# A change to a kernel

A Trainium2 kernel in raw Bass. Each change is traced through the code before it is run; then its result is given, and at the end why.

## The inputs

From the reference program:

~~~python
kernel_name = 'mk_macaron_d1_jaxref_r8_cac156'
_drawn_inputs = setup_inputs
def setup_inputs(seed: int=0):
    np.random.seed(seed)
    _w = jnp.asarray
    def _L0_attn_setup():
        import jax, jax.numpy as jnp
        import numpy as np
        B, M, D, H, K, V = (4, 256, 128, 16, 64, 64)
        key = jax.random.key(seed)
        ks = jax.random.split(key, 5)
        return {'x': jax.random.normal(ks[0], (B, M, D), dtype=jnp.float32), 'P_q': jax.random.normal(ks[1], (H, D, K), dtype=jnp.float32) * 0.02, 'P_k': jax.random.normal(ks[2], (H, D, K), dtype=jnp.float32) * 0.02, 'P_v': jax.random.normal(ks[3], (H, D, V), dtype=jnp.float32) * 0.02, 'P_o': jax.random.normal(ks[4], (H, D, V), dtype=jnp.float32) * 0.02}
    _L0_attn_in = _L0_attn_setup()
    def _L0_ffn_setup():
        import jax, jax.numpy as jnp
        import numpy as np
        B, S, H = (2, 256, 128)
        E, F, K = (64, 64, 8)
        G, TG = (8, 4)
        SCALE = 2.5
        F_SH = 64
        def _gate(x, gate_w, gate_bias):
            scores = jax.nn.sigmoid(x @ gate_w.T)
            sc = scores + gate_bias[None, :]
            T = x.shape[0]
            group_scores = jax.lax.top_k(sc.reshape(T, G, E // G), 2)[0].sum(-1)
            _, gidx = jax.lax.top_k(group_scores, TG)
            gmask = jnp.zeros((T, G), sc.dtype).at[jnp.arange(T)[:, None], gidx].set(1.0)
            smask = jnp.repeat(gmask, E // G, axis=1)
            masked = jnp.where(smask > 0, sc, -jnp.inf)
            _, tidx = jax.lax.top_k(masked, K)
            tw = jnp.take_along_axis(scores, tidx, axis=1)
            tw = tw / (tw.sum(-1, keepdims=True) + 1e-20)
            return (tidx, tw * SCALE)
        key = jax.random.key(seed)
        ks = jax.random.split(key, 9)
        def w(k, shape, fan_in):
            return jax.random.normal(k, shape, jnp.float32) / np.float32(np.sqrt(fan_in))
        return {'hidden_states': jax.random.normal(ks[0], (B, S, H), jnp.float32), 'gate_w': w(ks[1], (E, H), H), 'gate_bias': jax.random.normal(ks[2], (E,), jnp.float32) * 0.01, 'We_gate': w(ks[3], (E, H, F), H), 'We_up': w(ks[4], (E, H, F), H), 'We_down': w(ks[5], (E, F, H), F), 'Ws_gate': w(ks[6], (H, F_SH), H), 'Ws_up': w(ks[7], (H, F_SH), H), 'Ws_down': w(ks[8], (F_SH, H), F_SH)}
    _L0_ffn_in = _L0_ffn_setup()
    _d = {'L0_attn_x': _L0_attn_in['x'], 'L0_attn_P_q': _L0_attn_in['P_q'], 'L0_attn_P_k': _L0_attn_in['P_k'], 'L0_attn_P_v': _L0_attn_in['P_v'], 'L0_attn_P_o': _L0_attn_in['P_o'], 'L0_ffn_gate_w': _L0_ffn_in['gate_w'], 'L0_ffn_gate_bias': _L0_ffn_in['gate_bias'], 'L0_ffn_We_gate': _L0_ffn_in['We_gate'], 'L0_ffn_We_up': _L0_ffn_in['We_up'], 'L0_ffn_We_down': _L0_ffn_in['We_down'], 'L0_ffn_Ws_gate': _L0_ffn_in['Ws_gate'], 'L0_ffn_Ws_up': _L0_ffn_in['Ws_up'], 'L0_ffn_Ws_down': _L0_ffn_in['Ws_down']}
    _x0 = _d['L0_attn_x']
    _d['L0_attn_x'] = jax.random.normal(jax.random.fold_in(jax.random.key(seed), 1), (16, 256, 128), dtype=_x0.dtype)
    del _x0
    return _d
def setup_inputs(seed=0):
    import zlib
    import numpy as np
    out = dict(_drawn_inputs(seed))
    spreads = {}
    factors = {'L0_attn_P_q': 6.67, 'L0_attn_P_k': 8.0}
    for name, (base, spread) in spreads.items():
        noise = np.random.default_rng([zlib.crc32(name.encode()), seed]).standard_normal(out[name].shape)
        drawn = base * np.exp(spread * noise) if base else spread * noise
        out[name] = jnp.asarray(drawn.astype(out[name].dtype))
    for name, factor in factors.items():
        out[name] = (out[name] * factor).astype(out[name].dtype)
    return out
~~~

## The kernel

This version passes the check below. Parts that the changes do not touch are left out, as marked.

~~~python
from contextlib import ExitStack
import concourse.bass as bass
from concourse import mybir
F32 = mybir.dt.float32
F32R = mybir.dt.float32r
BF16 = mybir.dt.bfloat16
ALU = mybir.AluOpType
ACT = mybir.ActivationFunctionType
AX_X = mybir.AxisListType.X
P = 128
D = 128
E = 64
F = 64
NG = 8
TOPK_GROUPS = 4
PAIRS = E // 2
SLOTS = PAIRS + 1
H = 16
HD = 64
SEQ = 256
CT = 4
CHUNK = CT * P
SCALE = 2.5
LN_EPS = 1e-5
OFF = -3.0e38
TAKEN = -3.3e38
MASKED = -1.0e30
LEAD_F = 6
LEAD_A = 3
def setup(nc, w, x, x_all, dr, psum):
    SW = 1024
    with ExitStack() as ctx:
        def sb(name, shape, dt=F32):
            return ctx.enter_context(nc.sbuf_tensor(name, shape, dt))
        def sem(name):
            return ctx.enter_context(nc.semaphore(name))
        NST = 6
# ... lines 38 to 73 left out
        def _(sp):
            for n, (_, _, src, shape) in enumerate(pieces):
                if n >= NST:
                    sp.wait_ge(lo_split, n - NST + 1)
                dst = staged(n)
                if len(shape) == 3:
                    dst = dst.rearrange("p (a b) -> p a b", b=shape[2])
                sp.dma_start(dst, src).then_inc(landed[n % NST], 16)
        @block.gpsimd
        def _(pool):
            nc.gpsimd.memset(w["ident"][:, :], 0.0).then_inc(const_step, 1)
            nc.gpsimd.memset(mask_raw[:, :, :], 0.0).then_inc(const_step, 1)
            pool.wait_ge(const_step, 2)
            nc.gpsimd.affine_select(out=w["ident"][:, :], in_=w["ident"][:, :], compare_op=ALU.not_equal,
                                    fill=1.0, base=0, pattern=[[-1, P]], channel_multiplier=1).then_inc(ident_ready, 1)
            nc.gpsimd.affine_select(out=mask_raw[:, :, :], in_=mask_raw[:, :, :], compare_op=ALU.is_ge,
                                    fill=MASKED, base=0, pattern=[[0, 2], [-1, P]],
                                    channel_multiplier=1).then_inc(ident_ready, 1)
            nc.gpsimd.memset(w["earlier"][:, :], 1.0).then_inc(const_step, 1)
            pool.wait_ge(const_step, 3)
            earlier = w["earlier"][:, :].rearrange("p (g h) -> p g h", h=NG)
            nc.gpsimd.affine_select(out=earlier, in_=earlier, compare_op=ALU.is_gt, fill=0.0, base=0,
                                    pattern=[[1, NG], [-1, NG]], channel_multiplier=0).then_inc(const_step, 1)
            nc.gpsimd.memset(w["minus_half"][:, :], -0.5).then_inc(const_step, 1)
            nc.gpsimd.memset(w["eps"][:, :], LN_EPS).then_inc(const_step, 1)
            for kind in ("gw_hi", "gw_lo"):
                nc.gpsimd.memset(w[kind][:, E:P].bitcast(F32), 0.0).then_inc(const_step, 1)
            for kind in ("wg_hi", "wg_lo", "wu_hi", "wu_lo"):
                nc.gpsimd.memset(w[kind][:, PAIRS * P + F:SLOTS * P].bitcast(F32), 0.0).then_inc(const_step, 1)
            for j in range(4):
                n = SW // P
                v = sel_raw[:, :].rearrange("p (n t c) -> p n t c", t=2, c=F)
                if j >= 1:
                    pool.wait_ge(sel_copied, j)
                nc.gpsimd.memset(sel_raw[:, :], 0.0).then_inc(sel_step, 1)
                for half in range(2):
                    pool.wait_ge(sel_step, 3 * j + half + 1)
                    nc.gpsimd.affine_select(out=v, in_=v, compare_op=ALU.not_equal, fill=1.0,
                                            base=-(half * E + 2 * j * n), pattern=[[-2, n], [-1, 2], [0, F]],
                                            channel_multiplier=1).then_inc(sel_step, 1)
        @block.scalar
        def _(act):
            act.dma_start(x_all[:, 0:CT, :], x[:, 0:CT, :]).then_inc(x_landed, 16)
            act.dma_start(gw_raw[:, :], dr["gw"]).then_inc(small_landed, 16)
            act.dma_start(w["bias"][:, :], dr["gb"]).then_inc(small_landed, 16)
            act.dma_start(po_raw[:, :].rearrange("d (h v) -> d h v", v=HD),
                          dr["po"].rearrange("h d v -> d h v")).then_inc(small_landed, 16)
            act.dma_start(x_all[:, CT:, :], x[:, CT:, :]).then_inc(x_landed, 16)
            act.wait_ge(ident_ready, 2)
            nc.scalar.copy(w["mask"][:, :], mask_raw[:, :, :].rearrange("p a b -> p (a b)"))
            nc.scalar.copy(w["ident_b"][:, :], w["ident"][:, :])
            act.wait_ge(turned, 1)
            nc.scalar.copy(w["gw_hi"][:, 0:E], psum[2][:, 0:E]).then_inc(gw_hi, 1)
            for j in range(4):
                act.wait_ge(sel_step, 3 * j + 3)
                nc.scalar.copy(w["sel"][:, j * SW:(j + 1) * SW], sel_raw[:, :]).then_inc(sel_copied, 1)
            for n, (hi, _, _, _) in enumerate(pieces):
                act.wait_ge(landed[n % NST], 16 * (n // NST + 1))
                nc.scalar.copy(hi, staged(n)).then_inc(hi_split, 1)
            act.wait_ge(x_landed, 32)
        @block.vector
        def _(dve):
            for kind in ("wd_hi", "wd_lo"):
                nc.vector.memset(w[kind][F:P, PAIRS * P:SLOTS * P].bitcast(F32), 0.0)
            dve.wait_ge(gw_hi, 1)
            nc.vector.tensor_tensor(w["gw_lo"][:, 0:E], psum[2][:, 0:E], w["gw_hi"][:, 0:E].bitcast(F32),
                                    ALU.subtract)
            for b in range(2):
                dve.wait_ge(turned, b + 2)
                nc.vector.tensor_copy(w["po"][:, 4 * b * P:4 * (b + 1) * P], psum[b][:, :])
            for n, (hi, lo, _, _) in enumerate(pieces):
                dve.wait_ge(hi_split, n + 1)
                nc.vector.tensor_tensor(lo, staged(n), hi.bitcast(F32), ALU.subtract).then_inc(lo_split, 1)
        @block.tensor
        def _(pe):
            pe.wait_ge(ident_ready, 1)
            pe.wait_ge(small_landed, 48)
            nc.tensor.transpose(psum[2][:, 0:E], gw_raw[:, :], w["ident"][0:E, 0:E]).then_inc(turned, 1)
            for b in range(2):
                for j in range(4):
                    mm = nc.tensor.transpose(psum[b][:, j * P:(j + 1) * P],
                                             po_raw[:, (4 * b + j) * P:(4 * b + j + 1) * P], w["ident"][:, :])
                mm.then_inc(turned, 1)
def ffn(nc, tag, w, x_all, psum, out):
    NC = x_all.shape[1] // CT
    gate_bank, up_bank, mix_bank = psum[0:2], psum[2:4], psum[4:6]
    acc, misc = psum[6], psum[7]
    with ExitStack() as ctx:
        def sb(name, shape, dt=F32):
            return ctx.enter_context(nc.sbuf_tensor(tag + name, shape, dt))
        def sem(name):
            return ctx.enter_context(nc.semaphore(tag + name))
        xn = sb("xn", [P, CT, D])
# ... lines 167 to 171 left out
        xT_hi = sb("xT_hi", [P, 2 * CHUNK], F32R)
        xT_lo = sb("xT_lo", [P, 2 * CHUNK], F32R)
# ... lines 174 to 177 left out
        yT = sb("yT", [P, CHUNK])
# ... lines 179 to 192 left out
        yT_done, y_turned, x_updated = sem("yT_done"), sem("y_turned"), sem("x_updated")
        ln_step, rstd_step, xn_turned = sem("ln_step"), sem("rstd_step"), sem("xn_turned")
        xT_hi_done, xT_lo_done = sem("xT_hi_done"), sem("xT_lo_done")
        logits_done, score_done, route_step = sem("logits_done"), sem("score_done"), sem("route_step")
        mix_turned, mixT_done, stored = sem("mix_turned"), sem("mixT_done"), sem("stored")
        LN_STEPS = 3
        ROUTE_STEPS = 27
        ROUTE_FROM = 16
        def place(c, q):
            return (c, q) if q < SLOTS else (c + 1, q - SLOTS)
        def tiles(c):
            return slice(c * CT, (c + 1) * CT) if isinstance(c, int) else bass.ds(c * CT, CT)
# ... lines 205 to 219 left out
        def _(pe):
            def turn_xn(n):
                pe.wait_ge(ln_step, LN_STEPS * n + 3)
                for j in range(CT):
                    mm = nc.tensor.transpose(misc[:, j * P:(j + 1) * P], xn[:, j, :], w["ident"][:, :])
                mm.then_inc(xn_turned, 1)
            def logits(n):
                pe.wait_ge(xT_lo_done, n + 1)
                for a, (wk, xt) in enumerate((("gw_hi", xT_hi), ("gw_lo", xT_hi), ("gw_hi", xT_lo))):
                    mm = nc.tensor.matmul(misc[:, :], w[wk][:, :], xt[:, half(n, CHUNK)],
                                          start=(a == 0), stop=(a == 2))
                mm.then_inc(logits_done, 1)
            def turn_logits(n):
                pe.wait_ge(score_done, 2 * n + 1)
                for j in range(CT):
                    mm = nc.tensor.transpose(misc[:, j * P:(j + 1) * P], yT[:, j * P:(j + 1) * P], w["ident"][:, :])
                mm.then_inc(logits_done, 1)
            def turn_mix(n):
                pe.wait_ge(route_step, ROUTE_STEPS * (n + 1))
                pe.wait_ge(score_done, 2 * n + 2)
                for j in range(CT):
                    mm = nc.tensor.transpose(misc[:, j * P:(j + 1) * P],
                                             mix[:, j, :, :].rearrange("p a b -> p (a b)"), w["ident"][:, :])
                mm.then_inc(mix_turned, 1)
            def three(bank, kind, p, rhs_hi, rhs_lo, start=True, stop=True):
                hi, lo = w[kind + "_hi"][:, p * P:(p + 1) * P], w[kind + "_lo"][:, p * P:(p + 1) * P]
                nc.tensor.matmul(bank[:, :], hi, rhs_hi, start=start, stop=False)
# ... lines 247 to 286 left out
            def turn_y(c, last):
                pe.wait_ge(yT_done, c + 1)
                pe.wait_ge(mixT_done, c + 1 if last else c + 2)
                for j in range(CT):
                    mm = nc.tensor.transpose(misc[:, j * P:(j + 1) * P], yT[:, j * P:(j + 1) * P], w["ident"][:, :])
                mm.then_inc(y_turned, 1)
            def slot(c, q, last):
                if q < SLOTS or not last:
                    up(*place(c, q))
                if 3 <= q < SLOTS + 3 or (q >= SLOTS + 3 and not last):
                    down(*place(c, q - 3))
                if not last and q >= LEAD_F:
                    if q == 10:
                        turn_xn(c + 1)
                    if q == 12:
                        logits(c + 1)
                    if q == 14:
                        turn_logits(c + 1)
                    if q == 31:
                        turn_mix(c + 1)
                if q == SLOTS + 4:
                    turn_y(c, last)
# ... lines 309 to 314 left out
        def _(act):
            def xT_high(n):
                act.wait_ge(xn_turned, n + 1)
                nc.scalar.copy(xT_hi[:, half(n, CHUNK)], misc[:, :]).then_inc(xT_hi_done, 1)
            def sigmoid(n):
                act.wait_ge(logits_done, 2 * n + 1)
                nc.scalar.activation(yT[:, :], misc[:, :], ACT.Sigmoid).then_inc(score_done, 1)
            def copy_score(n):
                act.wait_ge(logits_done, 2 * n + 2)
                if not (isinstance(n, int) and n == 0):
                    act.wait_ge(route_step, ROUTE_STEPS * n)
                nc.scalar.copy(score[:, :].rearrange("p (t e) -> p t e", e=E),
                               misc[:, :].rearrange("p (t n) -> p t n", n=P)[:, :, 0:E]).then_inc(score_done, 1)
            def copy_mixT(n):
                act.wait_ge(mix_turned, n + 1)
                nc.scalar.copy(mixT[:, half(n, CHUNK)], misc[:, :]).then_inc(mixT_done, 1)
            def silu(c, p):
                act.wait_ge(gate_done, SLOTS * c + p + 1)
                if p >= 3 or not (isinstance(c, int) and c == 0):
                    act.wait_ge(hid_lo_done, SLOTS * c + p - 2)
                bank = mix_bank[0] if p == PAIRS else gate_bank[p % 2]
                nc.scalar.activation(hid[:, p % 3, :], bank[:, :], ACT.Silu).then_inc(silu_done, 1)
            def high(c, p):
                if p == PAIRS:
                    act.wait_ge(gated, SLOTS * (c + 1))
                else:
                    act.wait_ge(weighted, PAIRS * c + p + 1)
                if p >= 3 or not (isinstance(c, int) and c == 0):
                    act.wait_ge(down_done, SLOTS * c + p - 2)
                nc.scalar.copy(hid_hi[:, p % 3, :], hid[:, p % 3, :]).then_inc(hid_hi_done, 1)
            def copy_y(c):
                act.wait_ge(down_done, SLOTS * (c + 1))
                nc.scalar.mul(yT[:, :], acc[:, :], 0.5).then_inc(yT_done, 1)
            def slot(c, q, last):
                if q == SLOTS + 3:
                    copy_y(c)
                if q < SLOTS or not last:
                    silu(*place(c, q))
                if 1 <= q < SLOTS + 1 or (q >= SLOTS + 1 and not last):
                    high(*place(c, q - 1))
                if not last and q >= LEAD_F:
                    if q == 10:
                        xT_high(c + 1)
                    if q == 12:
                        sigmoid(c + 1)
                    if q == 14:
                        copy_score(c + 1)
                    if q == 31:
                        copy_mixT(c + 1)
            xT_high(0)
            sigmoid(0)
            copy_score(0)
            copy_mixT(0)
            run(act, slot)
        @block.vector
        def _(dve):
# ... lines 371 to 394 left out
            def xT_low(n):
                dve.wait_ge(xT_hi_done, n + 1)
                nc.vector.tensor_tensor(xT_lo[:, half(n, CHUNK)], misc[:, :],
                                        xT_hi[:, half(n, CHUNK)].bitcast(F32), ALU.subtract).then_inc(xT_lo_done, 1)
            def route(n, i):
                tt, V = nc.vector.tensor_tensor, nc.vector
# ... lines 401 to 445 left out
                elif i == 13:
                    ins = V.tensor_scalar(drop[:, :], keep[:, :], -OFF, OFF, ALU.mult, ALU.add)
                elif i == 14:
                    ins = tt(v8(kept), v8(biased), by_group(keep), ALU.mult)
                elif i == 15:
                    ins = tt(v8(kept), v8(kept), by_group(drop), ALU.add)
                elif i == 16:
                    V.memset(hold[:, :], 0.0)
                    for j in range(CT):
                        ins = V.max(top8[:, j, :], kept[:, j * E:(j + 1) * E])
                elif i == 17:
                    V.memset(hold[:, :], 0.0)
                    for j in range(CT):
                        ins = V.match_replace(chosen[:, j * E:(j + 1) * E], top8[:, j, :],
                                              kept[:, j * E:(j + 1) * E], TAKEN)
                elif i == 18:
                    ins = tt(chosen[:, :], chosen[:, :], kept[:, :], ALU.not_equal)
                elif i == 19:
                    ins = tt(chosen[:, :], chosen[:, :], score[:, :], ALU.mult)
                elif i == 20:
                    ins = V.tensor_reduce(total[:, :], ties, AX_X, ALU.add)
                elif i == 21:
                    ins = V.tensor_scalar(total[:, :], total[:, :], 1e-20, None, ALU.add)
                elif i == 22:
                    ins = V.reciprocal(inv[:, :], total[:, :])
                elif i == 23:
                    ins = V.tensor_scalar(inv[:, :], inv[:, :], SCALE, None, ALU.mult)
                elif i == 24:
                    ins = tt(ties, ties, inv[:, :].rearrange("p (t a) -> p t a", a=1).to_broadcast([P, CT, E]), ALU.mult)
                elif i == 25:
                    ins = V.tensor_copy(mix[:, :, 0, :].bitcast(F32R), ties)
                elif i == 26:
                    ins = tt(mix[:, :, 1, :], ties, mix[:, :, 0, :], ALU.subtract)
                else:
                    return
                ins.then_inc(route_step, 1)
            def gated_product(c, p):
                dve.wait_ge(silu_done, SLOTS * c + p + 1)
                dve.wait_ge(up_done, SLOTS * c + p + 1)
                bank = mix_bank[1] if p == PAIRS else up_bank[p % 2]
                nc.vector.tensor_tensor(hid[:, p % 3, :], bank[:, :], hid[:, p % 3, :], ALU.mult).then_inc(gated, 1)
            def weighted_product(c, p):
                dve.wait_ge(gated, SLOTS * c + p + 1)
# ... lines 489 to 491 left out
            def update_x(c):
                dve.wait_ge(y_turned, c + 1)
                t = x_all[:, tiles(c), :].rearrange("p t d -> p (t d)")
                nc.vector.tensor_tensor(t, misc[:, :], t, ALU.add).then_inc(x_updated, 1)
            def slot(c, q, last):
                routing = not last and ROUTE_FROM <= q <= ROUTE_FROM + ROUTE_STEPS // 2
                if q < SLOTS or not last:
                    n, p = place(c, q)
                    gated_product(n, p)
                    if routing:
                        route(c + 1, 2 * (q - ROUTE_FROM))
                    if p < PAIRS:
                        weighted_product(n, p)
                    if routing:
                        route(c + 1, 2 * (q - ROUTE_FROM) + 1)
                if not last and q >= LEAD_F:
                    if q == 7:
                        ln_moments(c + 1)
                    if q == 8:
                        ln_apply(c + 1)
                    if q == 10:
                        xT_low(c + 1)
                if q == SLOTS + 4:
                    update_x(c)
# ... lines 516 to 522 left out
        def _(pool):
            def rstd_of(n):
                pool.wait_ge(ln_step, LN_STEPS * n + 2)
                nc.gpsimd.tensor_tensor(veps[:, :], moments[:, :, 1], w["eps"][:, 0:veps.shape[1]], ALU.add).then_inc(rstd_step, 1)
                pool.wait_ge(rstd_step, 2 * n + 1)
                if not (isinstance(n, int) and n == 0):
                    pool.wait_ge(ln_step, LN_STEPS * n)
                nc.gpsimd.tensor_tensor(rstd[:, :], veps[:, :], w["minus_half"][:, :], ALU.pow).then_inc(rstd_step, 1)
            def low(c, p):
                pool.wait_ge(hid_hi_done, SLOTS * c + p + 1)
                nc.gpsimd.tensor_tensor(hid_lo[:, p % 3, :], hid[:, p % 3, :],
                                        hid_hi[:, p % 3, :].bitcast(F32), ALU.subtract).then_inc(hid_lo_done, 1)
            def slot(c, q, last):
                if q < SLOTS or not last:
                    low(*place(c, q))
                if not last and q == 7:
                    rstd_of(c + 1)
            rstd_of(0)
            run(pool, slot)
        if out is not None:
            @block.sync
            def _(sp):
                with sp.Fori(0, NC) as c:
                    sp.wait_ge(x_updated, c + 1)
                    sp.dma_start(out[:, tiles(c), :], x_all[:, tiles(c), :]).then_inc(stored, 16)
                sp.wait_ge(stored, 16 * NC)
def attention(nc, w, x_all, psum):
    TB = SEQ // P
    NB = x_all.shape[1] // TB
    QUADS = H // 4
    STEPS = 2 * QUADS
    NPB = P + SEQ
    scores_late, scores_early = psum[0:2], psum[2]
    turn_bank = psum[3:5]
    o_bank, proj_bank, acc = psum[5], psum[6], psum[7]
    with ExitStack() as ctx:
        def sb(name, shape, dt=F32):
            return ctx.enter_context(nc.sbuf_tensor("a_" + name, shape, dt))
        def sem(name):
            return ctx.enter_context(nc.semaphore("a_" + name))
        xn = sb("xn", [P, TB, D])
        stats, moments = sb("stats", [P, TB, 6]), sb("moments", [P, TB, 2])
        veps, rstd = sb("veps", [P, TB]), sb("rstd", [P, TB])
        hold = sb("hold", [P, 1])
        xT_hi = sb("xT_hi", [P, 2, SEQ], F32R)
        xT_lo = sb("xT_lo", [P, 2, SEQ], F32R)
        qT = sb("qT", [P, 2, 2, SEQ])
        kZ = sb("kZ", [P, 2, 2, 2, SEQ])
        v = sb("v", [P, 2, TB, 4 * HD])
        prob = sb("prob", [P, 2, 4 * NPB])
        probT = sb("probT", [P, 4 * NPB])
        oT = sb("oT", [P, 2, 2, SEQ])
        yT = sb("yT", [P, SEQ])
        top, bias = sb("top", [P, 2, 2, 2, 2]), sb("bias", [P, 2, 2, 2, 2])
        mass, inv = sb("mass", [P, 2, 2, 2, 2]), sb("inv", [P, 2, 2, 2, 2])
        zeroed = sem("zeroed")
        ln_step, rstd_step, xn_turned = sem("ln_step"), sem("rstd_step"), sem("xn_turned")
        xT_hi_done, xT_lo_done = sem("xT_hi_done"), sem("xT_lo_done")
        proj_done, proj_read = sem("proj_done"), sem("proj_read")
        scores_done, top_step, bias_done = sem("scores_done"), sem("top_step"), sem("bias_done")
        exp_done, inv_done, normed = sem("exp_done"), sem("inv_done"), sem("normed")
        prob_turned, probT_done = sem("prob_turned"), sem("probT_done")
        o_done, oT_done, out_done = sem("o_done"), sem("oT_done"), sem("out_done")
        yT_done, y_turned, x_updated = sem("yT_done"), sem("y_turned"), sem("x_updated")
        LN_STEPS = 3
        def at(c, k):
            return STEPS * c + k, 2 * c + k // QUADS
        def tiles(b):
            return slice(b * TB, (b + 1) * TB) if isinstance(b, int) else bass.ds(b * TB, TB)
        def run(engine, engine_slot):
            for k in range(LEAD_A):
# ... lines 594 to 596 left out
                    engine_slot(c, k, False)
            for k in range(LEAD_A, STEPS + LEAD_A):
                engine_slot(NB // 2 - 1, k, True)
        block = ctx.enter_context(nc.Block())
        @block.tensor
        def _(pe):
            def turn_xn(c, k):
                s, b = at(c, k)
                pe.wait_ge(ln_step, LN_STEPS * (b + 1) + 3)
                pe.wait_ge(proj_read, 3 * s + 3)
                turn_xn_tiles()
            def turn_xn_tiles():
                for j in range(TB):
                    mm = nc.tensor.transpose(proj_bank[:, j * P:(j + 1) * P], xn[:, j, :], w["ident"][:, :])
                mm.then_inc(xn_turned, 1)
            def project_qk(c, k, a, last):
                s, b = at(c, k)
                side, quad = k // QUADS % 2, k % QUADS
                xh, xl = xT_hi[:, side, :], xT_lo[:, side, :]
                if a == 0 and quad == 0:
                    pe.wait_ge(xT_lo_done, b + 1)
                if a == 0 and quad == 2 and k >= LEAD_A:
                    pe.wait_ge(x_updated, b)
                if a == 0 and quad == 3 and not (last and k == STEPS - 1):
                    pe.wait_ge(xT_lo_done, b + 2)
                pe.wait_ge(proj_read, 3 * s + a)
                kind = ("pq", "pk")[a]
                for pair in range(2):
                    cols = slice((2 * quad + pair) * P, (2 * quad + pair + 1) * P)
                    o = proj_bank[:, pair * SEQ:(pair + 1) * SEQ]
                    hi, lo = w[kind + "_hi"][:, cols], w[kind + "_lo"][:, cols]
                    nc.tensor.matmul(o, hi, xh, start=True, stop=False)
                    nc.tensor.matmul(o, lo, xh, start=False, stop=False)
                    mm = nc.tensor.matmul(o, hi, xl, start=False, stop=True)
                mm.then_inc(proj_done, 1)
            def project_v(c, k):
                s, _ = at(c, k)
                side, quad = k // QUADS % 2, k % QUADS
                xh, xl = xT_hi[:, side, :], xT_lo[:, side, :]
                pe.wait_ge(proj_read, 3 * s + 2)
                cols = slice(quad * 4 * HD, (quad + 1) * 4 * HD)
                hi, lo = w["pv_hi"][:, cols], w["pv_lo"][:, cols]
                for j in range(TB):
                    o = proj_bank[:, j * SEQ:(j + 1) * SEQ]
                    t = slice(j * P, (j + 1) * P)
                    nc.tensor.matmul(o, xh[:, t], hi, start=True, stop=False)
                    nc.tensor.matmul(o, xh[:, t], lo, start=False, stop=False)
                    mm = nc.tensor.matmul(o, xl[:, t], hi, start=False, stop=True)
                mm.then_inc(proj_done, 1)
            def scores(c, k):
                s, _ = at(c, k)
                i = k % 2
                pe.wait_ge(proj_read, 3 * s + 2)
                pe.wait_ge(exp_done, 2 * s)
                for pair in range(2):
                    early = scores_early[:, pair * SEQ:(pair + 1) * SEQ]
                    nc.tensor.matmul(early, qT[:, i, pair, 0:P], kZ[:, i, pair, :, 0:P], start=True, stop=False)
                    nc.tensor.matmul(early, w["ident_b"][:, :], w["mask"][:, :], start=False, stop=True)
                for pair in range(2):
                    late = scores_late[pair]
                    nc.tensor.matmul(late[:, :], qT[:, i, pair, P:SEQ], kZ[:, i, pair, :, :], start=True, stop=False)
                    nc.tensor.matmul(late[:, :].rearrange("p (h n) -> p h n", h=2)[:, :, P:SEQ], w["ident_b"][:, :],
                                     w["mask"][:, :], start=False, stop=True).then_inc(scores_done, 1)
            def turn_prob(c, k, g):
                s, _ = at(c, k)
                pe.wait_ge(normed, 2 * s + (1 if g == 0 else 2))
                if not (isinstance(c, int) and c == 0 and 3 * k + g < 2):
                    pe.wait_ge(probT_done, 3 * s + g - 1)
                bank = turn_bank[(3 * k + g) % 2]
                for j in range(4):
                    n = 4 * g + j
                    mm = nc.tensor.transpose(bank[:, j * P:(j + 1) * P], prob[:, k % 2, n * P:(n + 1) * P],
                                             w["ident"][:, :])
                mm.then_inc(prob_turned, 1)
            def weigh_values(c, k):
                s, _ = at(c, k)
                i = k % 2
                pe.wait_ge(proj_read, 3 * s + 3)
                pe.wait_ge(oT_done, s)
                for pair in range(2):
                    pe.wait_ge(probT_done, 3 * s + 2 + pair)
                    for kb in range(2):
                        for h in range(2):
                            hh = 2 * pair + h
                            cols = slice(hh * NPB + kb * SEQ, hh * NPB + (SEQ if kb == 0 else NPB))
                            mm = nc.tensor.matmul(o_bank[h * HD:(h + 1) * HD, pair * SEQ + kb * P:(pair + 1) * SEQ],
                                                  v[:, i, kb, hh * HD:(hh + 1) * HD], probT[:, cols],
                                                  start=(kb == 0), stop=(kb == 1))
                mm.then_inc(o_done, 1)
            def output(c, k):
                s, b = at(c, k)
                quad = k % QUADS
                pe.wait_ge(oT_done, s + 1)
                if quad == 0:
                    pe.wait_ge(yT_done, b)
                for pair in range(2):
                    n = 2 * quad + pair
                    mm = nc.tensor.matmul(acc[:, 0:SEQ], w["po"][:, n * P:(n + 1) * P],
                                          oT[:, k % 2, pair, :], start=(n == 0), stop=(n == 2 * QUADS - 1))
                mm.then_inc(out_done, 1)
            def turn_y(c, k, live):
                s, b = at(c, k)
                pe.wait_ge(yT_done, b)
                if live:
                    pe.wait_ge(proj_read, 3 * s + 3)
                for j in range(TB):
                    mm = nc.tensor.transpose(proj_bank[:, j * P:(j + 1) * P], yT[:, j * P:(j + 1) * P],
                                             w["ident"][:, :])
                mm.then_inc(y_turned, 1)
            def slot(c, k, last):
                live = k < STEPS or not last
                soft = k >= 1 and (k - 1 < STEPS or not last)
                if live:
                    project_qk(c, k, 0, last)
                if k >= 2 and (k - 2 < STEPS or not last):
                    output(c, k - 2)
                if live:
                    project_qk(c, k, 1, last)
                if soft:
                    turn_prob(c, k - 1, 0)
                if live:
                    project_v(c, k)
                if soft:
                    turn_prob(c, k - 1, 1)
                    turn_prob(c, k - 1, 2)
                if k % QUADS == 1 and k >= LEAD_A:
                    turn_y(c, k, live)
                if k % QUADS == 2 and not last:
                    turn_xn(c, k)
                if live:
                    scores(c, k)
                if soft:
                    weigh_values(c, k - 1)
            pe.wait_ge(ln_step, LN_STEPS)
            turn_xn_tiles()
            run(pe, slot)
        @block.scalar
        def _(act):
            def xT_high(n, side):
                act.wait_ge(xn_turned, n + 1)
                nc.scalar.copy(xT_hi[:, side, :], proj_bank[:, 0:SEQ]).then_inc(xT_hi_done, 1)
            def exps(c, k):
                s, _ = at(c, k)
                i = k % 2
                if not (isinstance(c, int) and c == 0 and k < 2):
                    act.wait_ge(prob_turned, 3 * s - 3)
                for pair in range(2):
                    act.wait_ge(bias_done, 2 * s + pair + 1)
                    early = scores_early[:, pair * SEQ:(pair + 1) * SEQ]
                    for h in range(2):
                        o = (2 * pair + h) * NPB
                        nc.scalar.activation(prob[:, i, o:o + P], early[:, h * P:(h + 1) * P], ACT.Exp,
                                             bias=bias[:, i, pair, 0, h:h + 1], scale=HD ** -0.5,
                                             accum_out=mass[:, i, pair, 0, h:h + 1])
                        e = nc.scalar.activation(prob[:, i, o + P:o + NPB],
                                                 scores_late[pair][:, h * SEQ:(h + 1) * SEQ], ACT.Exp,
                                                 bias=bias[:, i, pair, 1, h:h + 1], scale=HD ** -0.5,
                                                 accum_out=mass[:, i, pair, 1, h:h + 1])
                    e.then_inc(exp_done, 1)
            def copy_k(c, k):
                s, _ = at(c, k)
                if not (isinstance(c, int) and c == 0 and k < 2):
                    act.wait_ge(scores_done, 2 * s - 2)
                act.wait_ge(proj_done, 3 * s + 2)
                for h in range(2):
                    rows = slice(h * HD, (h + 1) * HD)
                    cp = nc.scalar.copy(kZ[rows, k % 2, :, h, :], proj_bank[rows, :].rearrange("p (a n) -> p a n", a=2))
                cp.then_inc(proj_read, 1)
            def copy_probT(c, k):
                s, _ = at(c, k)
                for g in range(3):
                    act.wait_ge(prob_turned, 3 * s + g + 1)
                    if g == 0:
                        act.wait_ge(o_done, s)
                    nc.scalar.copy(probT[:, g * 4 * P:(g + 1) * 4 * P],
                                   turn_bank[(3 * k + g) % 2][:, :]).then_inc(probT_done, 1)
            def copy_y(c, k):
                _, b = at(c, k)
                act.wait_ge(out_done, QUADS * b)
                nc.scalar.copy(yT[:, :], acc[:, 0:SEQ]).then_inc(yT_done, 1)
            def slot(c, k, last):
                soft = k >= 1 and (k - 1 < STEPS or not last)
                if soft:
                    exps(c, k - 1)
                if k < STEPS or not last:
                    copy_k(c, k)
                if k % QUADS == 1 and k >= LEAD_A:
                    copy_y(c, k)
                if soft:
                    copy_probT(c, k - 1)
                if k % QUADS == 2 and not last:
                    xT_high(at(c, k)[1] + 1, (k // QUADS + 1) % 2)
            xT_high(0, 0)
            run(act, slot)
        @block.vector
        def _(dve):
            def ln_moments(n):
                if not (isinstance(n, int) and n == 0):
                    dve.wait_ge(rstd_step, 2 * n)
                for j in range(TB):
                    i = nc.vector.bn_stats(stats[:, j, :], x_all[:, tiles(n), :][:, j, :])
                i.then_inc(ln_step, 1)
                dve.wait_ge(ln_step, LN_STEPS * n + 1)
                nc.vector.memset(hold[:, :], 0.0)
                for j in range(TB):
                    i = nc.vector.bn_aggr(moments[:, j, :], stats[:, j, :])
                i.then_inc(ln_step, 1)
            def ln_apply(n):
                dve.wait_ge(rstd_step, 2 * n + 2)
                dve.wait_ge(xn_turned, n)
                for j in range(TB):
                    i = nc.vector.tensor_scalar(xn[:, j, :], x_all[:, tiles(n), :][:, j, :], moments[:, j, 0:1],
                                                rstd[:, j:j + 1], ALU.subtract, ALU.mult)
                i.then_inc(ln_step, 1)
            def xT_low(n, side):
                dve.wait_ge(xT_hi_done, n + 1)
                nc.vector.tensor_tensor(xT_lo[:, side, :], proj_bank[:, 0:SEQ], xT_hi[:, side, :].bitcast(F32),
                                        ALU.subtract).then_inc(xT_lo_done, 1)
            def copy_q(c, k):
                s, _ = at(c, k)
                if not (isinstance(c, int) and c == 0 and k < 2):
                    dve.wait_ge(scores_done, 2 * s - 2)
                dve.wait_ge(proj_done, 3 * s + 1)
                nc.vector.tensor_copy(qT[:, k % 2, :, :], proj_bank[:, :].rearrange("p (a n) -> p a n", a=2))\
                    .then_inc(proj_read, 1)
            def copy_v(c, k):
                s, _ = at(c, k)
                if not (isinstance(c, int) and c == 0 and k < 2):
                    dve.wait_ge(o_done, s - 1)
                dve.wait_ge(proj_done, 3 * s + 3)
                nc.vector.tensor_copy(v[:, k % 2, :, :], proj_bank[:, :].rearrange("p (a n) -> p a n", a=TB))\
                    .then_inc(proj_read, 1)
            def normalise(c, k, pair):
                s, _ = at(c, k)
                i = k % 2
                dve.wait_ge(exp_done, 2 * s + pair + 1)
                nc.vector.reciprocal(inv[:, i, pair, :, :], mass[:, i, pair, :, :]).then_inc(inv_done, 1)
                dve.wait_ge(inv_done, 2 * s + pair + 1)
                for h in range(2):
                    o = (2 * pair + h) * NPB
                    for late, (a, b) in enumerate(((o, o + P), (o + P, o + NPB))):
                        m = nc.vector.tensor_scalar(prob[:, i, a:b], prob[:, i, a:b],
                                                    inv[:, i, pair, late, h:h + 1], None, ALU.mult)
                m.then_inc(normed, 1)
            def copy_o(c, k):
                s, _ = at(c, k)
                if not (isinstance(c, int) and c == 0 and k < 2):
                    dve.wait_ge(out_done, s - 1)
                dve.wait_ge(o_done, s + 1)
                nc.vector.tensor_copy(oT[:, k % 2, :, :], o_bank[:, :].rearrange("p (a n) -> p a n", a=2))\
                    .then_inc(oT_done, 1)
            def maxima(c, k):
# ... lines 849 to 855 left out
                    late = scores_late[pair][:, :].rearrange("p (h n) -> p h n", h=2)
                    nc.vector.tensor_reduce(top[:, i, pair, 1, :], late, AX_X, ALU.max).then_inc(top_step, 1)
                    dve.wait_ge(top_step, 2 * s + pair + 1)
                    nc.vector.tensor_scalar(bias[:, i, pair, :, :], top[:, i, pair, :, :], -HD ** -0.5, None,
                                            ALU.mult).then_inc(bias_done, 1)
            def update_x(c, k):
                _, b = at(c, k)
                dve.wait_ge(y_turned, b)
                t = x_all[:, tiles(b - 1), :].rearrange("p t d -> p (t d)")
                nc.vector.tensor_tensor(t, proj_bank[:, 0:SEQ], t, ALU.add).then_inc(x_updated, 1)
            def slot(c, k, last):
                live = k < STEPS or not last
                soft = k >= 1 and (k - 1 < STEPS or not last)
                b = at(c, k)[1]
                if k >= 2 and (k - 2 < STEPS or not last):
                    copy_o(c, k - 2)
                if live:
                    copy_q(c, k)
                if soft:
                    normalise(c, k - 1, 0)
                    normalise(c, k - 1, 1)
                if k % QUADS == 1 and not last:
                    ln_moments(b + 1)
                if live:
                    copy_v(c, k)
                if k % QUADS == 1 and k >= LEAD_A:
                    update_x(c, k)
                if k % QUADS == 2 and not last:
                    xT_low(b + 1, (k // QUADS + 1) % 2)
                if live:
                    maxima(c, k)
                if k % QUADS == 1 and not last:
                    ln_apply(b + 1)
            for i in range(2):
                for h in range(2):
                    rows = slice((1 - h) * HD, (2 - h) * HD)
                    nc.vector.memset(kZ[rows, i, :, h, :], 0.0)
            ln_moments(0)
            ln_apply(0)
# ... lines 895 to 897 left out
        def _(pool):
            def rstd_of(n):
                pool.wait_ge(ln_step, LN_STEPS * n + 2)
                nc.gpsimd.tensor_tensor(veps[:, :], moments[:, :, 1], w["eps"][:, 0:veps.shape[1]], ALU.add).then_inc(rstd_step, 1)
                pool.wait_ge(rstd_step, 2 * n + 1)
                nc.gpsimd.tensor_tensor(rstd[:, :], veps[:, :], w["minus_half"][:, 0:TB], ALU.pow)\
                    .then_inc(rstd_step, 1)
            rstd_of(0)
            with pool.Fori(1, NB) as n:
                rstd_of(n)
def macaron(nc, x, P_q, P_k, P_v, P_o, gate_w, gate_bias, We_gate, We_up, We_down, Ws_gate, Ws_up, Ws_down, out):
    B, M, _ = x.shape
# ... lines 910 to 915 left out
    with ExitStack() as ctx:
        def sb(name, shape, dt=F32):
            return ctx.enter_context(nc.sbuf_tensor(name, shape, dt))
# ... lines 919 to 929 left out
        w["bias"] = sb("gate_bias", [P, E])
        w["ident"] = sb("ident", [P, P])
        w["ident_b"] = sb("ident_b", [P, P], BF16)
        w["mask"] = sb("mask", [P, 2 * P], BF16)
# ... lines 934 to 936 left out
        psum = [ctx.enter_context(nc.psum_tensor(f"bank{i}", [P, 512], F32)) for i in range(8)]
        setup(nc, w, x_v, x_all, dr, psum)
        ffn(nc, "f1_", w, x_all, psum, None)
        attention(nc, w, x_all, psum)
        ffn(nc, "f2_", w, x_all, psum, out_v)
_INS = ["L0_attn_x", "L0_attn_P_q", "L0_attn_P_k", "L0_attn_P_v", "L0_attn_P_o", "L0_ffn_gate_w", "L0_ffn_gate_bias",
        "L0_ffn_We_gate", "L0_ffn_We_up", "L0_ffn_We_down", "L0_ffn_Ws_gate", "L0_ffn_Ws_up", "L0_ffn_Ws_down"]
def kernel(**inputs):
# ... lines 945 to 950 left out
    for name in _INS:
        a = _np.ascontiguousarray(inputs[name])
        arrays[f"in_{name}"] = a
        args.append(nc.dram_tensor(f"in_{name}", a.shape, _mybir.dt.from_np(a.dtype), kind="ExternalInput").ap())
    x = arrays["in_L0_attn_x"]
    out = nc.dram_tensor("out_0", x.shape, _mybir.dt.from_np(x.dtype), kind="ExternalOutput").ap()
# ... lines 957 to 960 left out
~~~

## The check

Each version is built for the chip and then run in the instruction-level simulator with its race detector on. The run must end, and the outputs must be finite and agree with the reference within bounds. A version can fail by a data race, a semaphore race, a deadlock, NaN or inf, wrong values, a read of memory that it has not written, or a refusal by the build. The simulator fills memory that was never written with NaN and refuses most reads of bytes that still belong to an earlier tile. The race detector takes semaphore waits and drains, with what follows from them, as order. Queue order serves between TensorE's matmuls and transposes, except in the row-tile case below; on another engine it does not order a compute instruction's write after an earlier compute instruction's read, whatever the distance. It also counts as data races, when nothing orders them, two engines on one PSUM bank and 32-partition quadrant, reads included; two matmuls from different row tiles of one tiling mode into one bank and quadrant; and two Pool instructions in which different Q7 cores both read or both write the same 16 partitions, the cores being counted from each operand's start partition. A wait on an engine's compute instruction covers its earlier compute instructions. Most reads of SBUF or PSUM bytes last written under another tensor's name are refused, padding included.

## Change 1, to the kernel above

~~~diff
--- before.py
+++ after.py
@@ -553,8 +553,11 @@
     STEPS = 2 * QUADS
     NPB = P + SEQ
     scores_late, scores_early = psum[0:2], psum[2]
-    turn_bank = psum[3:5]
-    o_bank, proj_bank, acc = psum[5], psum[6], psum[7]
+    ring = psum[3:6]
+    q_bank = v_bank = ring[0]
+    k_bank = ring[1]
+    turn_bank = (ring[2], ring[1], ring[2])
+    o_bank, acc = psum[6], psum[7]
     with ExitStack() as ctx:
         def sb(name, shape, dt=F32):
             return ctx.enter_context(nc.sbuf_tensor("a_" + name, shape, dt))
@@ -607,7 +610,7 @@
                 turn_xn_tiles()
             def turn_xn_tiles():
                 for j in range(TB):
-                    mm = nc.tensor.transpose(proj_bank[:, j * P:(j + 1) * P], xn[:, j, :], w["ident"][:, :])
+                    mm = nc.tensor.transpose(v_bank[:, j * P:(j + 1) * P], xn[:, j, :], w["ident"][:, :])
                 mm.then_inc(xn_turned, 1)
             def project_qk(c, k, a, last):
                 s, b = at(c, k)
@@ -619,11 +622,14 @@
                     pe.wait_ge(x_updated, b)
                 if a == 0 and quad == 3 and not (last and k == STEPS - 1):
                     pe.wait_ge(xT_lo_done, b + 2)
-                pe.wait_ge(proj_read, 3 * s + a)
+                if a == 0:
+                    pe.wait_ge(proj_read, 3 * s)
+                elif not (isinstance(c, int) and c == 0 and k < 2):
+                    pe.wait_ge(probT_done, 3 * s - 4)
                 kind = ("pq", "pk")[a]
                 for pair in range(2):
                     cols = slice((2 * quad + pair) * P, (2 * quad + pair + 1) * P)
-                    o = proj_bank[:, pair * SEQ:(pair + 1) * SEQ]
+                    o = (q_bank, k_bank)[a][:, pair * SEQ:(pair + 1) * SEQ]
                     hi, lo = w[kind + "_hi"][:, cols], w[kind + "_lo"][:, cols]
                     nc.tensor.matmul(o, hi, xh, start=True, stop=False)
                     nc.tensor.matmul(o, lo, xh, start=False, stop=False)
@@ -633,11 +639,11 @@
                 s, _ = at(c, k)
                 side, quad = k // QUADS % 2, k % QUADS
                 xh, xl = xT_hi[:, side, :], xT_lo[:, side, :]
-                pe.wait_ge(proj_read, 3 * s + 2)
+                pe.wait_ge(proj_read, 3 * s + 1)
                 cols = slice(quad * 4 * HD, (quad + 1) * 4 * HD)
                 hi, lo = w["pv_hi"][:, cols], w["pv_lo"][:, cols]
                 for j in range(TB):
-                    o = proj_bank[:, j * SEQ:(j + 1) * SEQ]
+                    o = v_bank[:, j * SEQ:(j + 1) * SEQ]
                     t = slice(j * P, (j + 1) * P)
                     nc.tensor.matmul(o, xh[:, t], hi, start=True, stop=False)
                     nc.tensor.matmul(o, xh[:, t], lo, start=False, stop=False)
@@ -657,12 +663,16 @@
                     nc.tensor.matmul(late[:, :], qT[:, i, pair, P:SEQ], kZ[:, i, pair, :, :], start=True, stop=False)
                     nc.tensor.matmul(late[:, :].rearrange("p (h n) -> p h n", h=2)[:, :, P:SEQ], w["ident_b"][:, :],
                                      w["mask"][:, :], start=False, stop=True).then_inc(scores_done, 1)
-            def turn_prob(c, k, g):
+            def turn_prob(c, k, g, live):
                 s, _ = at(c, k)
                 pe.wait_ge(normed, 2 * s + (1 if g == 0 else 2))
-                if not (isinstance(c, int) and c == 0 and 3 * k + g < 2):
-                    pe.wait_ge(probT_done, 3 * s + g - 1)
-                bank = turn_bank[(3 * k + g) % 2]
+                if g == 1 and live:
+                    pe.wait_ge(proj_read, 3 * s + 5)
+                elif g == 2:
+                    pe.wait_ge(probT_done, 3 * s + 1)
+                elif not (isinstance(c, int) and c == 0 and k == 0):
+                    pe.wait_ge(probT_done, 3 * s - g)
+                bank = turn_bank[g]
                 for j in range(4):
                     n = 4 * g + j
                     mm = nc.tensor.transpose(bank[:, j * P:(j + 1) * P], prob[:, k % 2, n * P:(n + 1) * P],
@@ -700,7 +710,7 @@
                 if live:
                     pe.wait_ge(proj_read, 3 * s + 3)
                 for j in range(TB):
-                    mm = nc.tensor.transpose(proj_bank[:, j * P:(j + 1) * P], yT[:, j * P:(j + 1) * P],
+                    mm = nc.tensor.transpose(v_bank[:, j * P:(j + 1) * P], yT[:, j * P:(j + 1) * P],
                                              w["ident"][:, :])
                 mm.then_inc(y_turned, 1)
             def slot(c, k, last):
@@ -708,17 +718,16 @@
                 soft = k >= 1 and (k - 1 < STEPS or not last)
                 if live:
                     project_qk(c, k, 0, last)
+                    project_qk(c, k, 1, last)
                 if k >= 2 and (k - 2 < STEPS or not last):
                     output(c, k - 2)
-                if live:
-                    project_qk(c, k, 1, last)
                 if soft:
-                    turn_prob(c, k - 1, 0)
+                    turn_prob(c, k - 1, 0, live)
                 if live:
                     project_v(c, k)
                 if soft:
-                    turn_prob(c, k - 1, 1)
-                    turn_prob(c, k - 1, 2)
+                    turn_prob(c, k - 1, 1, live)
+                    turn_prob(c, k - 1, 2, live)
                 if k % QUADS == 1 and k >= LEAD_A:
                     turn_y(c, k, live)
                 if k % QUADS == 2 and not last:
@@ -734,7 +743,7 @@
         def _(act):
             def xT_high(n, side):
                 act.wait_ge(xn_turned, n + 1)
-                nc.scalar.copy(xT_hi[:, side, :], proj_bank[:, 0:SEQ]).then_inc(xT_hi_done, 1)
+                nc.scalar.copy(xT_hi[:, side, :], v_bank[:, 0:SEQ]).then_inc(xT_hi_done, 1)
             def exps(c, k):
                 s, _ = at(c, k)
                 i = k % 2
@@ -760,7 +769,7 @@
                 act.wait_ge(proj_done, 3 * s + 2)
                 for h in range(2):
                     rows = slice(h * HD, (h + 1) * HD)
-                    cp = nc.scalar.copy(kZ[rows, k % 2, :, h, :], proj_bank[rows, :].rearrange("p (a n) -> p a n", a=2))
+                    cp = nc.scalar.copy(kZ[rows, k % 2, :, h, :], k_bank[rows, :].rearrange("p (a n) -> p a n", a=2))
                 cp.then_inc(proj_read, 1)
             def copy_probT(c, k):
                 s, _ = at(c, k)
@@ -769,7 +778,7 @@
                     if g == 0:
                         act.wait_ge(o_done, s)
                     nc.scalar.copy(probT[:, g * 4 * P:(g + 1) * 4 * P],
-                                   turn_bank[(3 * k + g) % 2][:, :]).then_inc(probT_done, 1)
+                                   turn_bank[g][:, :]).then_inc(probT_done, 1)
             def copy_y(c, k):
                 _, b = at(c, k)
                 act.wait_ge(out_done, QUADS * b)
@@ -810,21 +819,21 @@
                 i.then_inc(ln_step, 1)
             def xT_low(n, side):
                 dve.wait_ge(xT_hi_done, n + 1)
-                nc.vector.tensor_tensor(xT_lo[:, side, :], proj_bank[:, 0:SEQ], xT_hi[:, side, :].bitcast(F32),
+                nc.vector.tensor_tensor(xT_lo[:, side, :], v_bank[:, 0:SEQ], xT_hi[:, side, :].bitcast(F32),
                                         ALU.subtract).then_inc(xT_lo_done, 1)
             def copy_q(c, k):
                 s, _ = at(c, k)
                 if not (isinstance(c, int) and c == 0 and k < 2):
                     dve.wait_ge(scores_done, 2 * s - 2)
                 dve.wait_ge(proj_done, 3 * s + 1)
-                nc.vector.tensor_copy(qT[:, k % 2, :, :], proj_bank[:, :].rearrange("p (a n) -> p a n", a=2))\
+                nc.vector.tensor_copy(qT[:, k % 2, :, :], q_bank[:, :].rearrange("p (a n) -> p a n", a=2))\
                     .then_inc(proj_read, 1)
             def copy_v(c, k):
                 s, _ = at(c, k)
                 if not (isinstance(c, int) and c == 0 and k < 2):
                     dve.wait_ge(o_done, s - 1)
                 dve.wait_ge(proj_done, 3 * s + 3)
-                nc.vector.tensor_copy(v[:, k % 2, :, :], proj_bank[:, :].rearrange("p (a n) -> p a n", a=TB))\
+                nc.vector.tensor_copy(v[:, k % 2, :, :], v_bank[:, :].rearrange("p (a n) -> p a n", a=TB))\
                     .then_inc(proj_read, 1)
             def normalise(c, k, pair):
                 s, _ = at(c, k)
@@ -862,7 +871,7 @@
                 _, b = at(c, k)
                 dve.wait_ge(y_turned, b)
                 t = x_all[:, tiles(b - 1), :].rearrange("p t d -> p (t d)")
-                nc.vector.tensor_tensor(t, proj_bank[:, 0:SEQ], t, ALU.add).then_inc(x_updated, 1)
+                nc.vector.tensor_tensor(t, v_bank[:, 0:SEQ], t, ALU.add).then_inc(x_updated, 1)
             def slot(c, k, last):
                 live = k < STEPS or not last
                 soft = k >= 1 and (k - 1 < STEPS or not last)
~~~

### Trace

1. Hunks in order.
- Banks: `proj_bank` (psum[6]) and `turn_bank` (psum[3:5]) become `ring = psum[3:6]`. `q_bank` and `v_bank` are psum[3], `k_bank` is psum[4], and `turn_bank` is (psum[5], psum[4], psum[5]). `o_bank` moves to psum[6]; `acc` stays psum[7].
- `turn_xn_tiles`, `turn_y`, `xT_high`, `xT_low`, `update_x`: now on `v_bank`.
- `project_qk`: a=0 waits `proj_read >= 3s`; a=1 waits `probT_done >= 3s-4` and no longer waits on `proj_read`.
- `project_v`: wait lowered from 3s+2 to 3s+1; writes `v_bank`.
- `turn_prob`: new argument `live`, new waits, bank by g.
- PE `slot`: K projection moved ahead of `output`.
- `copy_k`, `copy_q`, `copy_v`, `copy_probT`: read the new banks.

2. Bank psum[5], written by `turn_prob` g=0 and g=2. Does g=0 of step s wait for the reader of g=2 of step s-1? That reader is the third `probT_done` of step s-1, total 3s. The wait is `probT_done, 3 * s - g` with g=0, so 3s. For g=2 the earlier reader is g=0 of the same step, total 3s+1, and the wait is 3s+1. `probT_done` rises only on ACT, in order. At s=0 g=0 skips the wait and nothing in this block used psum[5] before. The ring's third bank is guarded.

3. Bank psum[4], shared by K projection and `turn_prob` g=1. In slot s the PE issues K(s), then later g=1 of step s-1. Before K(s) the last transposes there were g=1 of step s-2, issued in slot s-1; its reader brings `probT_done` to 3(s-2)+2 = 3s-4, which is the wait. With s=0 and s=1 no such transposes exist yet, matching the skip `c == 0 and k < 2`. In the drain, g=1 with `live` false waits 3s-1, the g=1 copy of the step before. The live case waits `proj_read, 3 * s + 5`; for step s-1 this is 3s+2, meant as "q and k of step s read". Whether that count identifies those two copies is examined in steps 5 and 6.

4. Can the new waits form a cycle? In slot s, K(s) needs `copy_probT(s-2)`, which ACT runs in its slot s-1. g=1 of s-1 needs `copy_k(s)`, which ACT runs after `exps(s-1)`; that needs `bias_done` from `maxima(s-1)` and `prob_turned >= 3(s-1)-3`, both from earlier slots. DVE's `copy_q(s)` needs `proj_done >= 3s+1` and `scores_done >= 2s-2`, both satisfied by earlier PE work. `copy_v(s)` follows `normalise(s-1)`, which needs `exps(s-1)`. Moving `output` after K only delays it, and K does not wait for it. No cycle is visible.

5. Who increments `proj_read`? `copy_q` on DVE, `copy_k` on ACT, `copy_v` on DVE. In the version before, `pe.wait_ge(proj_read, 3 * s + a)` held K(s) until q(s) was copied, and `project_v` waited 3s+2, so the three increments came strictly as q, k, v. The change drops the a=1 wait. Trip s=0: the PE waits `proj_read >= 0`, issues Q into psum[3] (`proj_done` 1), then issues K into psum[4] without any wait on the Q copy (`proj_done` 2). DVE's `copy_q` waits `proj_done >= 1`; ACT's `copy_k` waits `proj_done >= 2`. Is there a path from `copy_q(0)` to `copy_k(0)`? `copy_k` waits only on `proj_done` here; ACT earlier ran `xT_high(0, 0)`, and `exps` is not run at k=0. The PE reached `proj_done` 2 without waiting for DVE's copy. No path exists. The increments to 1 and 2 are therefore unordered across DVE and ACT.

6. Which waits can be met by the wrong one? `project_v` at s=0 waits `proj_read >= 1`. Either `copy_q`'s or `copy_k`'s increment meets it. If `copy_k` comes first, V matmuls write psum[3] while `copy_q` may still read it, since `v_bank` is `q_bank`. The ambiguity is present at the very first trip, whatever the timing.
Next, `scores` waits `proj_read >= 3s+2`, 2 at s=0. After `project_v`, DVE can add the q and v increments while ACT's `copy_k(0)` is unfinished, so 2 can be reached without kZ being written. The g=1 wait of step 3 is ambiguous in the same way: it follows `project_v` in the queue.
At a middle trip, s=5, `project_v` waits 16. Does something else order q before k there? `copy_q(5)` and `copy_k(5)` both wait `scores_done >= 8`; `copy_q` waits `proj_done >= 16`, `copy_k` waits `proj_done >= 17`; K(5) waits `probT_done >= 11`. ACT's `exps(4)` depends on `maxima(4)` of DVE's previous slot, not on `copy_q(5)`. In the last live step the same pair stands.

7. Are the waits at 3s and 3s+3 affected? All three increments of a step are needed for those totals, and Q(s+1) waits 3s+3 before the next step's increments start. They name a full set, so Q's overwrite of psum[3] after `copy_v` is sound. `turn_xn` and `turn_y` wait 3s+3 as well and are closed. After `turn_y`, Q at quad 2 waits `x_updated`; after `turn_xn`, Q at quad 3 waits `xT_lo_done, b + 2`. Both protect psum[3] as the former `proj_bank` was protected.

8. Would the finding show as a data race instead? On a nominal schedule Q's matmuls finish before K's, so `copy_q` starts first, and its increment likely brings `proj_read` to 1 before V begins. The bytes then come out right, and the run-time order that V observes includes `copy_q`. The memory conflict is possible, while the ambiguous wait is structural. The Trainium skill's overview says engines run in parallel and synchronise only through semaphores, so no queue fact orders ACT's increment after DVE's.

9. Operands: every new bank is [P, 512] F32; slices stay within 512 columns, and DVE and ACT may read PSUM. No SBUF growth. `ring[0]` and the others are tensors of the same names written before being read: psum[3] by `turn_xn_tiles` before `xT_high`, psum[4] by K before `copy_k`. The PE is the only writer.

10. Weighing: banks and slot order hold up, apart from the waits that lean on partial counts of `proj_read`. The certain fault is that one semaphore receives unordered increments from DVE and ACT while `project_v` waits for 3s+1 and `scores` for 3s+2. It is met first at s=0 of the attention block, in `project_v`. A bank conflict on psum[3] is the consequence, and second in rank. The forecast is a semaphore race.

Verdict before the run: it fails with a semaphore race (chance of passing: 5 in 100).

### Result

The version failed with a semaphore race.

~~~text
SemaphoreRace: Activation (I-4375) increments semaphore 147:a_proj_read from 1 to 2 and is not ordered after PE (I-3125)'s wait for it >= 1, which can be met by DVE (I-4945) (incremented it to 1) and also by this update: on hardware the wait may pass after either.
~~~

## Trying a fix

Steps 5 and 6 found this. PE (I-3125) waits for `a_proj_read` >= 1 in `project_v`; DVE (I-4945) and unordered Activation (I-4375) can each meet it. ACT's K copies need a semaphore of their own, and every partial or full count must follow.

~~~diff
--- before.py
+++ after.py
@@ -582,5 +582,5 @@
         ln_step, rstd_step, xn_turned = sem("ln_step"), sem("rstd_step"), sem("xn_turned")
         xT_hi_done, xT_lo_done = sem("xT_hi_done"), sem("xT_lo_done")
-        proj_done, proj_read = sem("proj_done"), sem("proj_read")
+        proj_done, proj_read, k_read = sem("proj_done"), sem("proj_read"), sem("k_read")
         scores_done, top_step, bias_done = sem("scores_done"), sem("top_step"), sem("bias_done")
         exp_done, inv_done, normed = sem("exp_done"), sem("inv_done"), sem("normed")
@@ -607,5 +607,5 @@
                 s, b = at(c, k)
                 pe.wait_ge(ln_step, LN_STEPS * (b + 1) + 3)
-                pe.wait_ge(proj_read, 3 * s + 3)
+                pe.wait_ge(proj_read, 2 * s + 2)
                 turn_xn_tiles()
             def turn_xn_tiles():
@@ -624,5 +624,5 @@
                     pe.wait_ge(xT_lo_done, b + 2)
                 if a == 0:
-                    pe.wait_ge(proj_read, 3 * s)
+                    pe.wait_ge(proj_read, 2 * s)
                 elif not (isinstance(c, int) and c == 0 and k < 2):
                     pe.wait_ge(probT_done, 3 * s - 4)
@@ -640,5 +640,5 @@
                 side, quad = k // QUADS % 2, k % QUADS
                 xh, xl = xT_hi[:, side, :], xT_lo[:, side, :]
-                pe.wait_ge(proj_read, 3 * s + 1)
+                pe.wait_ge(proj_read, 2 * s + 1)
                 cols = slice(quad * 4 * HD, (quad + 1) * 4 * HD)
                 hi, lo = w["pv_hi"][:, cols], w["pv_lo"][:, cols]
@@ -653,5 +653,5 @@
                 s, _ = at(c, k)
                 i = k % 2
-                pe.wait_ge(proj_read, 3 * s + 2)
+                pe.wait_ge(k_read, s + 1)
                 pe.wait_ge(exp_done, 2 * s)
                 for pair in range(2):
@@ -668,5 +668,5 @@
                 pe.wait_ge(normed, 2 * s + (1 if g == 0 else 2))
                 if g == 1 and live:
-                    pe.wait_ge(proj_read, 3 * s + 5)
+                    pe.wait_ge(k_read, s + 2)
                 elif g == 2:
                     pe.wait_ge(probT_done, 3 * s + 1)
@@ -682,5 +682,5 @@
                 s, _ = at(c, k)
                 i = k % 2
-                pe.wait_ge(proj_read, 3 * s + 3)
+                pe.wait_ge(proj_read, 2 * s + 2)
                 pe.wait_ge(oT_done, s)
                 for pair in range(2):
@@ -709,5 +709,5 @@
                 pe.wait_ge(yT_done, b)
                 if live:
-                    pe.wait_ge(proj_read, 3 * s + 3)
+                    pe.wait_ge(proj_read, 2 * s + 2)
                 for j in range(TB):
                     mm = nc.tensor.transpose(v_bank[:, j * P:(j + 1) * P], yT[:, j * P:(j + 1) * P],
@@ -771,5 +771,5 @@
                     rows = slice(h * HD, (h + 1) * HD)
                     cp = nc.scalar.copy(kZ[rows, k % 2, :, h, :], k_bank[rows, :].rearrange("p (a n) -> p a n", a=2))
-                cp.then_inc(proj_read, 1)
+                cp.then_inc(k_read, 1)
             def copy_probT(c, k):
                 s, _ = at(c, k)
~~~

`proj_read` now rises only on DVE, 2s+1 after Q and 2s+2 after V; `k_read` rises only on ACT, s+1 after K. `project_v` names the Q copy, and `scores` inherits that wait by PE order before waiting for K. The live g=1 turn names K of step s+1. One more semaphore is needed. A left-out use of `proj_read`, or a second race in the ring, is the remaining risk; neither looks likely. Chance of passing: 90 in 100.

The patched version passed the check.

The pass confirms the split: no semaphore race, data race, deadlock or wrong value was reported; the patched version was not run on a chip. The patch cures the fault and gives up neither the new banks nor the early K projection. Counts of 2s and 2s+2 no longer include K's copy, which `scores` awaits through `k_read`. The hunks were run together, so none is proven alone. The printed lines show no further place to mend.

## Why change 1 failed

The rule that decides, where each increment adds 1, as here, and the waiter does not already know the count to be reached: a wait for at least a count is safe from an increment it did not count only if that increment is ordered after the wait, or after the increments that it counted. Before the change, `pe.wait_ge(proj_read, 3 * s + a)` with a=1 supplied the second kind of order, since K was not issued until q had been copied. A chip could be harmed if ACT came first: V's matmuls would write psum[3] while `copy_q` may still read it, which the Trainium skill's PSUM page gives as a collision with wrong data.

The trace in hindsight. Step 5 decided it, by finding no path from `copy_q(0)` to `copy_k(0)` once the a=1 wait was gone; step 6 named the wait that the message reports. Both hold. The recounts hold as well: 3s-4 and 3s+2 in step 3; 16, 17, 8 and 11 at s=5 in step 6.

The result settles step 8's question of which fault is reported first. Step 7 is right that full counts were safe; they changed in the repair only because K's increment left `proj_read`. Step 4 names `maxima`, whose first lines are left out; the patched version now shows that the slot order does not deadlock.

To carry over. When a change drops a wait that made two engines' increments of one semaphore arrive in a fixed order, check every wait on a partial count of that semaphore and ask which increments can now meet it.
